# A change to a kernel

A Trainium2 kernel in raw Bass. Each change is traced through the code before it is run; then its result is given, and at the end why.

## The inputs

From the reference program:

~~~python
kernel_name = 'mk_audio_tower_d1_tok_audfeat256_r4_925321'
~~~

The reference program's inputs, by name, type and shape:

~~~text
x: float32 [128, 64, 750]
L0_tok_w: float32 [1, 64]
L0_tok_b: float32 [1]
L0_attn_w_qkv: float32 [192, 64]
L0_attn_b_qkv: float32 [192]
L0_attn_w_proj: float32 [64, 64]
L0_attn_b_proj: float32 [64]
L0_attn_scale: float32 []
L0_attn_riem_scale: float32 []
L0_attn_grassman_scale: float32 []
L0_attn_bn_gamma: float32 [24]
L0_attn_bn_beta: float32 [24]
L0_attn_bn_mean: float32 [24]
L0_attn_bn_var: float32 [24]
L0_attn_conv_w: float32 [8, 24]
L0_attn_conv_b: float32 [8]
L0_ffn_route_id: int32 [64]
L0_ffn_Wi: float32 [128, 64]
L0_ffn_bi: float32 [128]
L0_ffn_Wr: float32 [2, 16, 128, 128]
L0_ffn_br: float32 [2, 16, 128]
L0_ffn_Ws: float32 [2, 1, 128, 128]
L0_ffn_bs: float32 [2, 1, 128]
L0_ffn_Wo: float32 [64, 128]
L0_ffn_bo: float32 [64]
~~~

## The kernel

This version passes the check below. Parts that the changes do not touch are left out, as marked.

~~~python
from contextlib import ExitStack
import numpy as np
import concourse.bass as bass
import concourse.mybir as mybir
F32 = mybir.dt.float32
BF16 = mybir.dt.bfloat16
I32 = mybir.dt.int32
ALU = mybir.AluOpType
ACT = mybir.ActivationFunctionType
AX = mybir.AxisListType
B, C, T = 128, 64, 750
WIN = 8
N = (T + WIN - 1) // WIN
NP = 96
TP = N * WIN
H, D = 8, 8
PAIRS = B // 2
NT, NTAU = 6, 12
HID, EXP, LAYERS = 128, 16, 2
GP = 16
NG = PAIRS // GP
CP = 4
NCH = PAIRS // CP
HALF = TP // 2
LN_EPS = 1e-5
BN_EPS = 1e-5
def raw(ap, offset, pattern):
    return bass.AP(ap.tensor, offset, pattern)
def score_pair(pe, x_g, x_in, ps_score, k, a, n, turn):
    if n % 4 == 0:
        pe.wait_ge(x_in[a][n // 4], 16 * (turn + 1))
    for half in range(2):
        mm = pe.matmul(ps_score[32 * half:32 * half + 32, 0:HALF], k["score_w"][:, n, :],
                       x_g[:, a, n, half * HALF:half * HALF + HALF], start=(n == 0), stop=(n == GP - 1))
    return mm
def constants(nc, p, x_g, x_in, ps_score, k):
    sem = nc.semaphore
    with ExitStack() as ctx:
# ... lines 39 to 44 left out
        mask4 = ctx.enter_context(nc.sbuf_tensor("mask4", [128, 4], F32))
        bn_rows = ctx.enter_context(nc.sbuf_tensor("bn_rows", [128, 4, 24], F32))
        dot_sum = ctx.enter_context(nc.sbuf_tensor("dot_sum", [128, 1], F32))
        w_in = ctx.enter_context(nc.sbuf_tensor("w_in", [128, 4, 64], F32))
        wi_in = ctx.enter_context(nc.sbuf_tensor("wi_in", [128, 64], F32))
        wo_in = ctx.enter_context(nc.sbuf_tensor("wo_in", [64, 128], F32))
        bias_in = ctx.enter_context(nc.sbuf_tensor("bias_in", [35, 128], F32))
        cols = k["cols"]
        tokw, conv2, conv_rows = cols[:, 5:6], cols[:, 24:32], cols[:, 32:56]
        bn_col = cols[:, 8:12].rearrange("p (n v) -> p n v", n=2)
        route_f = ctx.enter_context(nc.sbuf_tensor("route_f", [1, 5, PAIRS], F32))
        ps_t = ctx.enter_context(nc.psum_tensor("ps_t", [128, 2, 512], F32))
        block = ctx.enter_context(nc.Block())
        LOADS = []
        marks = {}
        @block.sync
        def _(sp):
            def load(dst, src):
                sp.dma_start(dst, src).then_inc(param_in, 16)
                LOADS.append(1)
# ... lines 65 to 72 stand in the diff
            load(k["route_in"][:, :], p["route_id"])
            sp.wait_ge(param_in, 16 * len(LOADS))
        n_loads = len(LOADS)
        @block.gpsimd
        def _(pool):
            done = 0
            def step(ins):
                nonlocal done
                done += 1
                ins.then_inc(pool_step, 1)
                pool.wait_ge(pool_step, done)
            def diagonal(view, base, pattern, mult):
                step(pool.affine_select(out=view, in_=view, compare_op=ALU.not_equal, fill=1.0, base=base,
                                        pattern=pattern, channel_multiplier=mult))
            step(pool.memset(k["ident"][:], 0.0))
            step(pool.memset(k["score_w"][:], 0.0))
            diagonal(k["ident"][:], 0, [[-1, 128]], 1)
            for b in range(2):
                diagonal(k["score_w"][64 * b:64 * b + 64], -b, [[-2, GP], [1, 32]], 0)
            marks["score_w"] = done
            for name in ("w_bd", "w_tok", "wi_bd", "delta_q", "mean_w", "pair_sel"):
# ... lines 94 to 100 left out
            for b in range(2):
                q = slice(64 * b, 64 * b + 64)
                step(pool.memset(k["mean_w"][q, q], 1.0 / C))
# ... lines 104 to 118 left out
        def _(dve):
# ... lines 120 to 130 left out
            step(dve.tensor_scalar(bn_rows[:, 3, :], bn_rows[:, 3, :], BN_EPS, None, ALU.add))
            step(dve.tensor_scalar(bn_col[:, :, 1], bn_col[:, :, 1], BN_EPS, None, ALU.add))
            marks["bn"] = done
            dve.wait_ge(act_step, 2)
            step(dve.reciprocal(bn_rows[:, 3, :], bn_rows[:, 3, :]))
            step(dve.reciprocal(bn_col[:, :, 1], bn_col[:, :, 1]))
            step(dve.tensor_tensor(bn_rows[:, 0, :], bn_rows[:, 0, :], bn_rows[:, 3, :], ALU.mult))
            step(dve.tensor_tensor(bn_col[:, :, 0], bn_col[:, :, 0], bn_col[:, :, 1], ALU.mult))
            step(dve.tensor_tensor(bn_rows[:, 2, :], bn_rows[:, 2, :], bn_rows[:, 0, :], ALU.mult))
            step(dve.tensor_tensor(bn_rows[:, 1, :], bn_rows[:, 1, :], bn_rows[:, 2, :], ALU.subtract))
            step(dve.tensor_tensor(conv_rows, conv_rows, bn_rows[:, 1, :], ALU.mult))
            step(dve.tensor_reduce(dot_sum[:], conv_rows, AX.X, ALU.add))
            step(dve.tensor_tensor(k["conv_const"], k["conv_const"], dot_sum[:], ALU.add))
            step(dve.tensor_scalar(k["conv1"], k["conv1"], bn_col[:, 0, 0:1], cols[:, 6:7], ALU.mult, ALU.mult))
            step(dve.tensor_scalar(conv2, conv2, bn_col[:, 1, 0:1], cols[:, 7:8], ALU.mult, ALU.mult))
# ... lines 146 to 152 left out
            for b in range(2):
# ... lines 154 to 156 left out
                step(dve.tensor_copy(k["wi_bd"][q, b, :], ps_t[q, 1, 0:128]))
            step(dve.tensor_copy(k["wo_t"][:], ps_t[:, 1, 128:192]))
            step(dve.tensor_copy(k["ffn_bias"][:, 0:35], ps_t[:, 1, 192:227]))
            for l in range(LAYERS):
                step(dve.tensor_copy(k["ffn_w"][:, EXP, l, HID:HID + 1], k["ffn_bias"][:, 32 + l:33 + l]))
                step(dve.tensor_scalar(k["ffn_w"][:, 0:EXP, l, HID], k["ffn_bias"][:, 16 * l:16 * l + 16],
                                       k["ffn_bias"][:, 32 + l:33 + l], None, ALU.add))
# ... lines 164 to 168 left out
            step(dve.tensor_scalar(route_f[:, 3, :], route_f[:, 3, :], -float(EXP), None, ALU.add))
# ... lines 170 to 173 left out
                step(dve.tensor_reduce(k["batch_sel"][:, 64 * b:64 * b + 1], k["ident"][:, b:128:2], AX.X, ALU.add))
                step(dve.tensor_copy(k["batch_sel"][:, 64 * b + 1:64 * b + 64], k["batch_sel"][:, 64 * b:64 * b + 1].broadcast_to([128, 63])))
# ... lines 176 to 194 left out
        def _(act):
# ... lines 196 to 199 left out
            act.activation(bn_rows[:, 3, :], bn_rows[:, 3, :], ACT.Sqrt).then_inc(act_step, 1)
            act.activation(bn_col[:, :, 1], bn_col[:, :, 1], ACT.Sqrt).then_inc(act_step, 1)
        @block.tensor
        def _(pe):
            pe.wait_ge(param_in, 16 * n_loads)
            pe.wait_ge(pool_step, marks["score_w"])
            for s in range(4):
                mm = pe.transpose(ps_t[0:64, 0, s * 128:s * 128 + 128], w_in[:, s, :], k["ident"][:])
            mm = pe.transpose(ps_t[0:64, 1, 0:128], wi_in[:, :], k["ident"][:])
            for s in range(4):
                mm = pe.matmul(ps_t[64:128, 0, s * 128:s * 128 + 128], w_in[:, s, :], k["ident"][:], start=True, stop=True)
            mm.then_inc(pe_step, 1)
            pe.matmul(ps_t[64:128, 1, 0:128], wi_in[:, :], k["ident"][:], start=True, stop=True)
            pe.transpose(ps_t[:, 1, 128:192], wo_in[:, :], k["ident"][0:64, 0:64])
            pe.transpose(ps_t[:, 1, 192:227], bias_in[0:35, :], k["ident"][0:35, 0:35]).then_inc(pe_step, 1)
# ... lines 215 to 218 left out
def load_group(eng, x, x_g, x_in, g, a, used=()):
    rows = x.rearrange("b f t -> (b f) t").rearrange("(n p) t -> p n t", p=128)
    for q in range(GROUP_LOADS):
# ... lines 222 to 224 left out
        eng.dma_start(x_g[:, a, 4 * q:4 * q + 4, 0:T],
                      rows[:, slice(at, at + 4) if isinstance(g, int) else bass.ds(at, 4), :]).then_inc(x_in[a][q], 16)
def pool_windows(nc, x, x_g, x_in, ps_score, tokens, k):
    sem = nc.semaphore
    HP = GP // 2
    with ExitStack() as ctx:
# ... lines 231 to 233 left out
        soft = ctx.enter_context(nc.sbuf_tensor("soft", [64, N // 2, WIN], F32))
# ... lines 235 to 237 left out
        parts = ctx.enter_context(nc.sbuf_tensor("parts", [128, 2, 2, HALF], BF16))
        w_odd = ctx.enter_context(nc.sbuf_tensor("w_odd", [128, 2, TP], F32))
        prod = ctx.enter_context(nc.sbuf_tensor("prod", [128, 2, 2, TP], F32))
        ps_spread = ctx.enter_context(nc.psum_tensor("ps_spread", [128, 4, 512], F32))
        block = ctx.enter_context(nc.Block())
        flat = soft[:].rearrange("p w k -> p (w k)")
# ... lines 244 to 258 left out
        def _(pe):
            def score(a, n, turn):
                mm = score_pair(pe, x_g, x_in, ps_score, k, a, n, turn)
                if n == GP - 1:
                    mm.then_inc(s["scores_done"], 1)
            def group(g, a, twin, has_next):
# ... lines 265 to 268 left out
                for n in range(GP):
                    pe.wait_ge(s["odd_out" if n % 2 else "even_done"], g * HP + n // 2)
                    for half in range(2):
                        for part in range(2):
                            mm = pe.matmul(ps_spread[:, 2 * (n % 2) + half, 0:HALF], k["pair_sel"][:, half, n, :], parts[:, a, part, :],
                                           start=(part == 0), stop=(part == 1))
                    mm.then_inc(s["spread_done"], 1)
# ... lines 276 to 280 left out
        def parted(eng, i, a, part):
            if part == "hi":
                eng.wait_ge(s["weights_done"], i + 1)
                eng.activation(parts[0:64, a, 0, :], flat, ACT.Copy).then_inc(s["hi_done"], 1)
            if part == "rest":
                eng.wait_ge(s["hi_done"], i + 1)
                eng.tensor_tensor(rest[:], flat, parts[0:64, a, 0, :], ALU.subtract).then_inc(s["rest_done"], 1)
            if part == "mid":
                eng.wait_ge(s["rest_done"], i + 1)
                eng.activation(mid[:], rest[:], ACT.Copy).then_inc(s["mid_done"], 1)
                eng.wait_ge(s["mid_done"], i + 1)
                eng.activation(parts[64:128, a, 0, :], mid[:], ACT.Copy).then_inc(s["mid_moved"], 1)
# ... lines 293 to 296 left out
        def _(act):
            def softmax(i, a, part):
                if part == 0:
                    if not (isinstance(i, int) and i == 0):
                        act.wait_ge(s["scores_done"], i)
                    act.activation(flat, ps_score[:, 0:HALF], ACT.Identity, bias=k["tok_bias"]).then_inc(s["scores_out"], 1)
# ... lines 303 to 309 left out
            def group(g, a, twin, has_next):
                for n in range(HP):
# ... lines 312 to 314 left out
                    act.activation(halves(w_odd[:, n % 2, :]), ps_spread[:, 2:4, 0:HALF], ACT.Copy).then_inc(s["odd_out"], 1)
# ... lines 316 to 326 left out
        def _(pool):
            def group(g, a, twin, has_next):
                for n in range(HP):
                    pool.wait_ge(s["odd_out"], g * HP + n + 1)
# ... lines 331 to 346 left out
        def _(dve):
            def softmax(i, part):
# ... lines 349 to 355 left out
                if part == 1:
                    dve.wait_ge(s["exps"], i + 1)
                    dve.tensor_reduce(stat[:, 1, :], soft[:], AX.X, ALU.add).then_inc(s["sums_done"], 1)
# ... lines 359 to 365 left out
            def odd(g, n):
                dve.wait_ge(s["odd_done"], g * HP + n + 1)
                pooled(g, 2 * n + 1, 1, prod[:, 1, n % 2, :]).then_inc(s["odd_pooled"], 1)
# ... lines 369 to 383 left out
def span(c, n):
    return slice(c * n, c * n + n) if isinstance(c, int) else bass.ds(c * n, n)
def two_stages(eng, count, first, second, order):
    def both(c, a, n):
        for stage, part in order:
            if stage:
                second(part, c, a, n)
            else:
                first(part, c + 1, 1 - a, n + a)
    def alone(stage, which, c, a, n):
        for s, part in order:
            if s == which:
                stage(part, c, a, n)
    alone(first, 0, 0, 0, 0)
    with eng.Fori(0, count // 2 - 1) as n:
        both(2 * n, 0, n)
        both(2 * n + 1, 1, n)
    both(count - 2, 0, count // 2 - 1)
    alone(second, 1, count - 1, 1, count // 2 - 1)
def staggered(eng, count, stages):
    last = max(lag for lag, _ in stages)
    def edge(c):
        for lag, part in stages:
            if 0 <= c - lag < count:
                part(c - lag, (c - lag) % 2)
    peeled = max(2, last + last % 2)
    for c in range(peeled):
        edge(c)
    with eng.Fori(peeled // 2, count // 2) as twice:
        for parity in range(2):
            for lag, part in stages:
                part(2 * twice + parity - lag, (parity - lag) % 2)
    for c in range(count, count + last):
        edge(c)
def later(c, behind):
    return not isinstance(c, int) or c >= behind
def centre(nc, x_cm, xc, rstd_t, width, k, o_cm=None):
    sem = nc.semaphore
    tag = "c1_" if o_cm is not None else "c0_"
    with ExitStack() as ctx:
        names = "added proj_done mean_done centered squared var_done std_done rstd_done turned"
        s = {n: ctx.enter_context(sem(tag + n)) for n in names.split()}
        sq = ctx.enter_context(nc.sbuf_tensor(tag + "sq", [128, 2, CP, width], F32))
# ... lines 427 to 430 left out
        ps_var = ctx.enter_context(nc.psum_tensor(tag + "var", [width, 512], F32))
        ps_turn = ctx.enter_context(nc.psum_tensor(tag + "turn", [128, 512], F32))
        block = ctx.enter_context(nc.Block())
        W = CP * width
        def part_of(t, c):
            return t[:, span(c, CP), 0:width]
        def rows(bank):
            return bank.rearrange("p (r m) -> p r m", r=CP)
        @block.tensor
        def _(pe):
            def proj(c, a):
                if later(c, 2):
                    pe.wait_ge(s["added"], c - 1)
                pe.matmul(ps_proj[:, a, 0:W], k["w_bd"][:, 3, :], part_of(o_cm, c), start=True, stop=True).then_inc(s["proj_done"], 1)
            def mean(c, a):
# ... lines 446 to 448 left out
                pe.matmul(ps_mean[:, a, 0:W], k["mean_w"][:], part_of(x_cm, c), start=True, stop=True).then_inc(s["mean_done"], 1)
            def variance(c, a):
                pe.wait_ge(s["squared"], c + 1)
                for r in range(CP):
                    col = (c * CP + r) * 2
                    mm = pe.matmul(ps_var[:, slice(col, col + 2) if isinstance(c, int) else bass.ds(col, 2)], sq[:, a, r, :],
                                   k["mean_w"][:, 0:128:64], start=True, stop=True)
                mm.then_inc(s["var_done"], 1)
            staggered(pe, NCH, ([(0, proj)] if o_cm is not None else []) + [(1, mean), (3, variance)])
            pe.wait_ge(s["rstd_done"], 1)
            pe.transpose(ps_turn[:, 0:width], rstd[:], k["ident"][0:width, 0:width]).then_inc(s["turned"], 1)
        @block.scalar
        def _(act):
            def square(c, a):
# ... lines 463 to 465 left out
                act.activation(sq[:, a], part_of(xc, c), ACT.Square).then_inc(s["squared"], 1)
            staggered(act, NCH, [(0, square)])
            act.wait_ge(s["var_done"], NCH)
            act.activation(std[:], ps_var[:, 0:B], ACT.Sqrt, bias=k["ln_eps"][0:width, 0:1]).then_inc(s["std_done"], 1)
        @block.vector
        def _(dve):
            def add(c, a):
                dve.wait_ge(s["proj_done"], c + 1)
                dve.scalar_tensor_tensor(out=part_of(x_cm, c), in0=rows(ps_proj[:, a, 0:W]), scalar=k["proj_bias"],
                                         in1=part_of(x_cm, c), op0=ALU.add, op1=ALU.add).then_inc(s["added"], 1)
            def subtract(c, a):
# ... lines 477 to 479 left out
                dve.tensor_tensor(part_of(xc, c), part_of(x_cm, c), rows(ps_mean[:, a, 0:W]), ALU.subtract).then_inc(s["centered"], 1)
# ... lines 481 to 485 left out
            dve.reciprocal(rstd[:], std[:]).then_inc(s["rstd_done"], 1)
            dve.wait_ge(s["turned"], 1)
            dve.tensor_copy(rstd_t[:, 0:width], ps_turn[:, 0:width])
def mask_rstd(pool, rstd_t, rstd_of, rstd_done, masked, width, k):
    def mask(c, a):
        if later(c, 2):
            pool.wait_ge(rstd_done, c - 1)
# ... lines 493 to 495 left out
def project(nc, xc, rstd_t, gram, v_dram, top_dram, k):
    sem = nc.semaphore
    with ExitStack() as ctx:
        masked = ctx.enter_context(sem("masked"))
        rstd_done = ctx.enter_context(sem("rstd_done"))
        xn_done = ctx.enter_context(sem("xn_done"))
# ... lines 502 to 506 left out
        stored = [ctx.enter_context(sem(f"stored{a}")) for a in range(2)]
        rstd_of = ctx.enter_context(nc.sbuf_tensor("rstd_of", [128, 2, CP, NP], F32))
        xn = ctx.enter_context(nc.sbuf_tensor("xn", [128, 2, CP, NP], F32))
        tok = ctx.enter_context(nc.sbuf_tensor("tok", [96, 2, CP, 2, 192], F32))
        ps_rstd = ctx.enter_context(nc.psum_tensor("ps_rstd", [128, 512], F32))
        ps_tok = ctx.enter_context(nc.psum_tensor("ps_tok", [96, CP, 512], F32))
        ps_gram = ctx.enter_context(nc.psum_tensor("ps_gram", [128, 512], F32))
        block = ctx.enter_context(nc.Block())
        W = CP * NP
        def flat(view):
            return view.rearrange("p r m -> p (r m)")
        @block.sync
        def _(sp):
            def store(c, a):
                sp.wait_ge(tok_out, CP * (c + 1))
                sp.dma_start(v_dram[bass.ds(c * 2 * CP, 2 * CP)].rearrange("b m f -> m b f"),
                             tok[:, a].rearrange("p r b f -> p (r b) f")[:, :, 128:192]).then_inc(stored[a], 16)
                sp.dma_start(top_dram[bass.ds(c * 2 * CP, 2 * CP)].rearrange("b m f -> m b f"),
                             tok[0:8, a].rearrange("p r b f -> p (r b) f")[:, :, 0:128]).then_inc(stored[a], 16)
# ... lines 526 to 532 left out
        def _(pe):
            def spread(c, a):
                pe.wait_ge(masked, c + 1)
                pe.wait_ge(xn_done, c)
                pe.matmul(ps_rstd[:, 0:W], k["batch_sel"][:], flat(rstd_of[:, a]), start=True, stop=True).then_inc(rstd_done, 1)
# ... lines 538 to 544 left out
            def grams(c, a):
                pe.wait_ge(gram_out, c)
                pe.wait_ge(tok_out, CP * (c + 1))
                for r in range(CP):
                    for b in range(2):
                        for j in range(4):
                            rows = tok[0:N, a, r, b, 32 * j:32 * j + 32]
                            mm = pe.matmul(ps_gram[32 * j:32 * j + 32, 64 * r + 32 * b:64 * r + 32 * b + 32], rows, rows,
# ... lines 553 to 568 left out
        def _(dve):
            def normed(c, a):
                dve.wait_ge(rstd_done, c + 1)
                if later(c, 2):
                    dve.wait_ge(tok_done, CP * (c - 1))
                    dve.wait_ge(xn_kept, c - 1)
                dve.tensor_tensor(xn[:, a], xc[:, span(c, CP), :], ps_rstd[:, 0:W].rearrange("p (r m) -> p r m", r=CP),
                                  ALU.mult).then_inc(xn_done, 1)
            def rows_out(c, a):
                if later(c, 2):
                    dve.wait_ge(stored[a], 16 * (c - a))
                    dve.wait_ge(gram_done, c - 1)
                for r in range(CP):
                    dve.wait_ge(tok_done, CP * c + r + 1)
                    dve.tensor_tensor(tok[:, a, r].rearrange("p b f -> p (b f)"), ps_tok[:, r, 0:384],
                                      k["bias_row"][:].rearrange("p b f -> p (b f)"), ALU.add).then_inc(tok_out, 1)
            staggered(dve, NCH, [(0, normed), (1, rows_out)])
def orthogonalise(nc, p, gram, m_t, top_dram, xn, q_cm, k_cm, k):
    sem = nc.semaphore
    KH = 2 * H
    with ExitStack() as ctx:
        top_in = ctx.enter_context(sem("top_in"))
        aug_zero = ctx.enter_context(sem("aug_zero"))
        turned = ctx.enter_context(sem("turned"))
# ... lines 593 to 601 left out
        wr_in = ctx.enter_context(nc.sbuf_tensor("wr_in", [128, LAYERS, EXP + 1, HID], F32))
        aug = ctx.enter_context(nc.sbuf_tensor("aug", [128, KH, D, 3 * D], F32))
        top = ctx.enter_context(nc.sbuf_tensor("top", [128, D, KH, D], F32))
        rows = ctx.enter_context(nc.sbuf_tensor("head_rows", [128, KH, D, D], F32))
# ... lines 606 to 611 left out
        rs = ctx.enter_context(nc.sbuf_tensor("rs", [128, KH, D], F32))
# ... lines 613 to 616 left out
        ps_turn = ctx.enter_context(nc.psum_tensor("ps_turn", [128, 8, 512], F32))
# ... lines 618 to 620 left out
        def _(sp):
            sp.dma_start(top[:].rearrange("p n k d -> p (n k d)"), top_dram.rearrange("b m f -> b (m f)")).then_inc(top_in, 16)
            for l in range(LAYERS):
                sp.dma_start(wr_in[:, l, EXP, :], p["Ws"][l, 0]).then_inc(experts_in[l], 16)
                sp.dma_start(wr_in[:, l, 0:EXP, :], p["Wr"][l].rearrange("e o i -> o e i")).then_inc(experts_in[l], 16)
# ... lines 626 to 631 left out
        def _(act):
            def queries_keys(c, a):
                for s, out in enumerate((q_cm, k_cm)):
                    act.wait_ge(qk_done, 2 * c + s + 1)
                    act.activation(out[:, span(c, CP), :], ps_turn[:, 4 + 2 * a + s, 0:CP * NP].rearrange("p (r m) -> p r m", r=CP),
                                   ACT.Identity, bias=k["qkv_bias"][:, s:s + 1]).then_inc(qk_out, 1)
            act.wait_ge(top_in, 16)
            act.activation(aug[:, :, :, 2 * D:3 * D], top[:].rearrange("p n k d -> p k d n"), ACT.Copy).then_inc(top_turned, 1)
            staggered(act, NCH, [(0, queries_keys)])
            act.wait_ge(dve_step, DIAG_STEP)
            act.activation(rs[:], diag[:], ACT.Sqrt).then_inc(roots, 1)
            for n, (l, lo, hi) in enumerate(EXPERT_BANKS):
                act.wait_ge(experts_done, n + 1)
                act.activation(k["ffn_w"][:, lo:hi, l, 0:HID], ps_turn[:, 4 + n % 4, 0:HID * (hi - lo)].rearrange("p (e f) -> p e f", f=HID),
                               ACT.Copy).then_inc(experts_out, 1)
        @block.vector
        def _(dve):
# ... lines 649 to 660 left out
            for n in range(2):
                dve.wait_ge(turned, n + 1)
# ... lines 663 to 719 left out
        def _(pe):
            for e in range(D):
                for g in range(4):
                    mm = pe.matmul(ps_turn[:, e // 4, 128 * (e % 4):128 * (e % 4) + 128], gram[:, :, 8 * g + e], k["ident_g"][:, g, :],
                                   start=(g == 0), stop=(g == 3))
                if e % 4 == 3:
                    mm.then_inc(turned, 1)
            def queries_keys(c, a):
                if later(c, 2):
                    pe.wait_ge(qk_out, 2 * (c - 1))
                for s in range(2):
                    pe.matmul(ps_turn[:, 4 + 2 * a + s, 0:CP * NP], k["w_bd"][:, s, :], xn[:, span(c, CP), :], start=True, stop=True).then_inc(qk_done, 1)
            staggered(pe, NCH, [(0, queries_keys)])
            pe.wait_ge(qk_out, 2 * NCH)
            for n, (l, lo, hi) in enumerate(EXPERT_BANKS):
# ... lines 735 to 740 left out
                if lo == EXP:
                    pe.matmul(bank, wr_in[:, l, EXP, :], k["ident"][:], start=True, stop=False)
                    mm = pe.matmul(bank, k["ident"][:], k["ident"][:], start=False, stop=True)
                else:
                    pe.matmul(bank, k["ident"][:], k["ffn_w"][:, EXP:EXP + 1, l, 0:HID].broadcast_to([128, hi - lo, HID]),
                              start=True, stop=False, skip_group_check=True)
                    for e in range(lo, hi):
                        mm = pe.matmul(bank[:, HID * (e - lo):HID * (e - lo) + HID], wr_in[:, l, e, :], k["ident"][:],
                                       start=False, stop=True, skip_group_check=True)
                mm.then_inc(experts_done, 1)
            pe.wait_ge(dve_step, marks["m"])
            for d in range(D):
                mm = pe.transpose(ps_turn[:, 2 + d // 4, 128 * (d % 4):128 * (d % 4) + 128],
                                  m_sum[:, d].rearrange("p b h e -> p (b h e)"), k["ident"][:])
                if d % 4 == 3:
                    mm.then_inc(m_turned, 1)
EXPERT_BANKS = [(l, EXP, EXP + 1) for l in range(LAYERS)] + [(l, e, e + 4) for l in range(LAYERS) for e in range(0, EXP, 4)]
DIAG_STEP = 2 + 6 * (D - 1) + 1
def attend(nc, q_cm, k_cm, m_t, o_cm, v_dram, k):
    sem = nc.semaphore
    N2 = 2 * N
    with ExitStack() as ctx:
# ... lines 763 to 766 left out
        def sb(name, shape):
            return ctx.enter_context(nc.sbuf_tensor(name, shape, F32))
# ... lines 769 to 783 left out
        ps_dot = ctx.enter_context(nc.psum_tensor("ps_dot", [128, 2, 512], F32))
        ps_a = ctx.enter_context(nc.psum_tensor("ps_a", [128, 3, 512], F32))
        ps_x = ctx.enter_context(nc.psum_tensor("ps_x", [128, 512], F32))
        ps_b = ctx.enter_context(nc.psum_tensor("ps_b", [128, 512], F32))
        ps_o = ctx.enter_context(nc.psum_tensor("ps_o", [128, 512], F32))
# ... lines 789 to 797 left out
        def _(sp):
            def load(i, a):
                if not isinstance(i, int):
                    sp.wait_ge(s["v_ready"], i - 1)
                for b in range(2):
                    src = v_dram[span(2 * i + b, 1)].rearrange("b (mj mi t) f -> mi mj (b t f)", mi=2, t=NT)
                    for mi in range(2):
                        sp.dma_start(v_rep[64 * mi:64 * mi + 64, a, b, :], src[mi].unsqueeze(0).broadcast_to([8, 8, NT * C])).then_inc(v_in[a], 16)
# ... lines 806 to 812 left out
        def _(pool):
            def build(i, a, n):
                pool.tensor_tensor(m_blk[:, a], m_t[:, span(i, 1), :].broadcast_to([128, 16, D]),
                                   k["mask16"][:].unsqueeze(2).broadcast_to([128, 16, D]), ALU.mult).then_inc(s["m_ready"], 1)
# ... lines 817 to 824 left out
                for mi in range(2):
                    pool.tensor_tensor(k_mix[:, a, :, mi], key[:, NT * mi:NT * mi + NT].unsqueeze(2).broadcast_to([128, NT, H, 8]),
                                       k["conv1"].unsqueeze(1).unsqueeze(3).broadcast_to([128, NT, H, 8]), ALU.mult).then_inc(s["keys_ready"], 1)
# ... lines 828 to 832 left out
                for b in range(2):
                    mm = pool.tensor_tensor(v_blk[:, a, b].rearrange("p t (o d) -> p (t o) d", o=H),
                                            v_rep[:, a, b].rearrange("p (t o d) -> p (t o) d", o=H, t=NT),
                                            k["vmask"][:].rearrange("p t o -> p (t o)").unsqueeze(2).broadcast_to([128, NT * H, D]), ALU.mult)
                mm.then_inc(s["v_ready"], 1)
# ... lines 838 to 844 left out
        def _(pe):
# ... lines 846 to 850 left out
            def soft(prev, a, part):
                if part == 0:
                    pe.wait_ge(s["max_done"], prev + 1)
                    for b in range(2):
                        mm = pe.transpose(ps_x[0:N, 128 * b:128 * b + 128], top[:, N * b:N * b + N], k["ident"][:])
                    mm.then_inc(s["max_turned"], 1)
                if part == 1:
                    pe.wait_ge(s["max_ready"], prev + 1)
                    for mi in range(2):
                        for b in range(2):
                            mm = pe.matmul(ps_b[64 * mi:64 * mi + 64, N * b:N * b + N], top_e[:, b].rearrange("p o m -> p (o m)"),
                                           k["ident"][0:N, 0:N], start=True, stop=True)
                    mm.then_inc(s["max_spread"], 1)
                if part == 2:
                    pe.wait_ge(s["exp_done"], prev + 1)
                    pe.wait_ge(s["v_ready"], prev + 1)
                    pe.wait_ge(s["out_done"], prev)
# ... lines 868 to 872 left out
                    for n in range(2):
                        for b in range(2):
                            mm = pe.matmul(ps_o[64 * b:64 * b + 64, NP:NP + N], k["den_w"][:, n, :], sums[:, n, N * b:N * b + N],
                                           start=(n == 0), stop=(n == 1))
                    mm.then_inc(s["av_done"], 1)
            def step(i, a, has_prev, has_next):
# ... lines 879 to 882 left out
                for g in range(6):
# ... lines 884 to 886 left out
                    for t in (2 * j, 2 * j + 1):
                        mm = pe.matmul(ps_dot[:, g % 2, N2 * (t % 2):N2 * (t % 2) + N2],
                                       k_blk[:, a, mi * NT + t].rearrange("p k h m -> p (k h m)"), q_z[:, a, :], start=True, stop=True)
                    mm.then_inc(s["dots_done"], 1)
# ... lines 891 to 898 left out
                for j in range(3):
                    for t in (2 * j, 2 * j + 1):
                        mm = pe.matmul(ps_a[:, j, N2 * (t % 2):N2 * (t % 2) + N2], k_mix[:, a, t].rearrange("p q o m -> p (q o m)"),
                                       q_z[:, a, :], start=(t % 2 == 0), stop=False, skip_group_check=True)
                    if j == 2:
                        mm.then_inc(s["keys_used"], 1)
                    for mi in range(2):
                        pe.wait_ge(s["squared"], 6 * i + 2 * j + mi + 1)
                        mm = pe.matmul(ps_a[64 * mi:64 * mi + 64, j, 0:2 * N2], k["mix_w"][:], sq[:, 2 * j + mi, :],
                                       start=False, stop=True, skip_group_check=True)
                mm.then_inc(s["mixed"], 1)
# ... lines 910 to 917 left out
        def _(act):
            def turned_out(i, a):
                act.wait_ge(s["kt_done"], i + 1)
                if not (isinstance(i, int) and i < 2):
                    act.wait_ge(s["turned_ready"], i - 1)
                act.activation(k_turn[:, a, :], ps_x[:, 256:256 + NP], ACT.Copy).then_inc(s["kt_out"], 1)
            def shift_out(prev):
                act.wait_ge(s["max_spread"], prev + 1)
                act.wait_ge(s["sub_done"], prev)
                act.activation(shift[:], ps_b[:, 0:N2], ACT.Identity, bias=k["conv_const"]).then_inc(s["max_out"], 1)
            def exps(prev):
                act.wait_ge(s["sub_done"], prev + 1)
                act.activation(prob[:], prob[:], ACT.Exp, bias=k["conv_const"]).then_inc(s["exp_done"], 1)
# ... lines 931 to 947 left out
        def _(dve):
            def queries(i, a):
                if not (isinstance(i, int) and i < 2):
                    dve.wait_ge(s["keys_used"], i - 1)
                for b in range(2):
                    q = slice(64 * b, 64 * b + 64)
                    cp = dve.tensor_copy(q_z[q, a, N * b:N * b + N], q_cm[q, span(i, 1), 0:N])
                cp.then_inc(s["q_ready"], 1)
            def maxima(prev):
# ... lines 957 to 964 left out
                dve.tensor_tensor(top_e[:], top16[:, :, 0].unsqueeze(3).broadcast_to([N, 2, H, 8]),
                                  top16[:, :, 1].unsqueeze(3).broadcast_to([N, 2, H, 8]), ALU.max).then_inc(s["max_ready"], 1)
            def output(i):
# ... lines 968 to 970 left out
                dve.tensor_tensor(o_cm[:, span(i, 1), 0:N].rearrange("p i n -> p (i n)"), ps_o[:, 0:N], inv[:], ALU.mult).then_inc(s["out_done"], 1)
            def shifted(prev, first=False):
                dve.wait_ge(s["max_out"], prev + 1)
                dve.wait_ge(s["av_done"], prev)
                dve.tensor_tensor(prob[:].rearrange("p (j t) n -> p j t n", t=2), ps_a[:, :, 0:2 * N2].rearrange("p j (t n) -> p j t n", t=2),
                                  shift[:].unsqueeze(1).unsqueeze(1).broadcast_to([128, 3, 2, N2]), ALU.subtract).then_inc(s["sub_done"], 1)
            def sums_of(prev):
                dve.wait_ge(s["exp_done"], prev + 1)
                dve.tensor_reduce(sums[:, 0, :], prob[:, 0:4, :].rearrange("p t n -> p n t"), AX.X, ALU.add)
                dve.tensor_tensor(sums[:, 1, :], prob[:, 4, :], prob[:, 5, :], ALU.add).then_inc(s["sum_done"], 1)
# ... lines 981 to 987 left out
                    if has_prev == "two":
                        output(i - 2)
                    sums_of(i - 1)
            dve.memset(q_z[:], 0.0).then_inc(s["q_zero"], 1)
            dve.wait_ge(s["q_zero"], 1)
            queries(0, 0)
            step(0, 0, False, True)
            step(1, 1, True, True)
            with dve.Fori(1, (PAIRS) // 2 - 1) as twice:
                i = twice * 2
                step(i, 0, "two", True)
                step(i + 1, 1, "two", True)
            step(PAIRS - 2, 0, "two", True)
            step(PAIRS - 1, 1, "two", False)
            maxima(PAIRS - 1)
            shifted(PAIRS - 1)
            output(PAIRS - 2)
            sums_of(PAIRS - 1)
            output(PAIRS - 1)
LAYER_BANKS = (4, 5, 1, 2)
# ... lines 1008 to 1028 stand in the diff
        def _(sp):
            def store(c, a):
# ... lines 1031 to 1145 stand in the diff
            return ctx.enter_context(nc.sbuf_tensor(name, shape, dt))
        cols = sb("cols", [128, 56])
        k = {
            "ident": sb("ident", [128, 128]), "ident_g": sb("ident_g", [128, 4, 128]),
                        "mean_w": sb("mean_w", [128, 128]), "w_bd": sb("w_bd", [128, 4, 128]), "w_tok": sb("w_tok", [128, 2, 192]),
            "pair_mask": sb("pair_mask", [128, PAIRS]), "batch_sel": sb("batch_sel", [128, 128]),
            "wi_bd": sb("wi_bd", [128, 2, HID]), "wo_t": sb("wo_t", [128, C]), "mask16": sb("mask16", [128, 16]),
            "delta_q": sb("delta_q", [128, 16, 8]), "delta": sb("delta", [128, 8]), "hmask": sb("hmask", [128, 8]),
# ... lines 1154 to 1160 stand in the diff
        tokens = sb("tokens", [128, PAIRS, NP])
        v_dram = nc.dram_tensor("v_rows", (B, NP, C), F32).ap()
        top_dram = nc.dram_tensor("top_rows", (B, D, 2 * C), F32).ap()
        with ExitStack() as first:
            x_g = first.enter_context(nc.sbuf_tensor("x_g", [128, 2, GP, TP], F32))
            k["score_w"] = first.enter_context(nc.sbuf_tensor("score_w", [128, GP, 32], F32))
            k["pair_sel"] = first.enter_context(nc.sbuf_tensor("pair_sel", [128, 2, GP, 128], BF16))
            ps_score = first.enter_context(nc.psum_tensor("ps_score", [64, 512], F32))
            x_in = [[first.enter_context(nc.semaphore(f"x_in{a}{q}")) for q in range(GROUP_LOADS)] for a in range(2)]
            constants(nc, p, x_g, x_in, ps_score, k)
            pool_windows(nc, p["x"], x_g, x_in, ps_score, tokens, k)
        with nc.sbuf_tensor("q_cm", [128, PAIRS, NP], F32) as q_cm, nc.sbuf_tensor("k_cm", [128, PAIRS, NP], F32) as k_cm, \
                nc.sbuf_tensor("m_t", [128, PAIRS, D], F32) as m_t, nc.sbuf_tensor("rstd_t", [128, NP], F32) as rstd_t:
            with nc.sbuf_tensor("gram", [128, B, 32], F32) as gram:
                with nc.sbuf_tensor("xc", [128, PAIRS, NP], F32) as xc:
                    centre(nc, tokens, xc, rstd_t, NP, k)
                    project(nc, xc, rstd_t, gram, v_dram, top_dram, k)
                    orthogonalise(nc, p, gram, m_t, top_dram, xc, q_cm, k_cm, k)
            attend(nc, q_cm, k_cm, m_t, q_cm, v_dram, k)
            centre(nc, tokens, k_cm, rstd_t, N, k, q_cm)
            feed_forward(nc, tokens, k_cm, rstd_t, out, k)
def laid_out(given):
    g = {name.replace("L0_", "").replace("attn_", "").replace("ffn_", ""): np.asarray(a) for name, a in given.items()}
    def col(a):
        return np.asarray(a).reshape(-1, 1)
    def by_head(a):
        return np.tile(np.repeat(a, 8, axis=0), (2, 1))
    wide = np.repeat(np.asarray(g["conv_w"]).T[H:3 * H], 8, axis=0)
    columns = [
        np.tile(g["b_qkv"].reshape(3, C).T, (2, 1)),
        np.tile(col(g["b_proj"]), (2, 1)),
        np.repeat(col(g["tok_b"]), 128, axis=0),
        np.tile(col(g["tok_w"]), (2, 1)),
        np.repeat(col(g["scale"]), 128, axis=0),
        np.repeat(np.concatenate([col(g["riem_scale"]), col(g["grassman_scale"])]), 64, axis=0),
# ... lines 1196 to 1208 stand in the diff
        "biases": np.concatenate([g["br"].reshape(-1, HID), g["bs"].reshape(-1, HID), g["bi"].reshape(1, HID)]),
        "route_id": g["route_id"].reshape(1, PAIRS),
    }
def kernel(**inputs):
    import numpy as _np
    import concourse.bacc as _bacc
    from concourse import mybir as _mybir
    from concourse.bass_utils import run_bass_kernel_spmd as _run
    nc = _bacc.Bacc("TRN2", target_bir_lowering=False, num_devices=1)
    arrays, p = {}, {}
    for name, a in laid_out(inputs).items():
        a = _np.ascontiguousarray(a)
        arrays[f"in_{name}_dram"] = a
        p[name] = nc.dram_tensor(f"in_{name}_dram", a.shape, _mybir.dt.from_np(a.dtype), kind="ExternalInput").ap()
    out = nc.dram_tensor("out_0_dram", (B, N, C), F32, kind="ExternalOutput").ap()
    audio_layer(nc, p, out)
    r = _run(nc, [arrays], core_ids=[0])
    return r.results[0]["out_0_dram"]
~~~

## The check

Each version is built for the chip and then run in the instruction-level simulator with its race detector on. The run must end, and the outputs must be finite and agree with the reference within bounds. A version can fail by a data race, a semaphore race, a deadlock, NaN or inf, wrong values, a read of memory that it has not written, or a refusal by the build. The simulator fills memory that was never written with NaN and refuses most reads of bytes that still belong to an earlier tile.

## Change 1, to the kernel above

~~~diff
--- before.py
+++ after.py
@@ -65,8 +65,7 @@
             load(cols[:], p["columns"])
             load(w_in[:], p["square"])
             load(k["bias_row"][:].rearrange("n b f -> n (b f)"), raw(p["rows"], 0, [[0, NP], [1, 2 * 3 * C]]))
-            load(k["bo_row"][:].rearrange("n b f -> n (b f)"), raw(p["rows"], 2 * 3 * C, [[0, N], [1, 2 * C]]))
-            load(bn_rows[:].rearrange("p n f -> p (n f)"), raw(p["rows"], 2 * 4 * C, [[0, 128], [1, 4 * 3 * H]]))
+            load(bn_rows[:].rearrange("p n f -> p (n f)"), raw(p["rows"], 2 * 3 * C, [[0, 128], [1, 4 * 3 * H]]))
             load(wi_in[:, :], p["Wi"])
             load(wo_in[:, :], p["Wo"])
             load(bias_in[:, :], p["biases"])
@@ -1008,21 +1007,22 @@
 def feed_forward(nc, h1, xc, rstd_t, out, k):
     sem = nc.semaphore
     with ExitStack() as ctx:
-        names = ("h1_there masked rstd_done xn_done hid_done hid_out sel_done "
-                 "lay_done even_out odd_out out_done row_out")
+        names = ("masked rstd_done xn_done hid_done hid_out sel_done lay_done even_out odd_out "
+                 "wo_done summed turned row_out")
         s = {n: ctx.enter_context(sem("f_" + n)) for n in names.split()}
         stored = [ctx.enter_context(sem(f"out_stored{a}")) for a in range(2)]
         def sb(name, shape):
             return ctx.enter_context(nc.sbuf_tensor(name, shape, F32))
         rstd_of = sb("f_rstd_of", [128, 2, CP, N])
-        h1_of = sb("h1_of", [128, 2, CP, N])
         xn = sb("f_xn", [128, 2, CP, N])
-        hid = sb("hid", [128, 3, CP, 2, N])
+        hid = sb("hid", [128, 3, 2, CP, N])
         w_sel = sb("w_sel", [128, 2, CP, LAYERS, HID + 1])
+        final = sb("final", [128, CP, N])
         rows = sb("rows", [N, 2, CP, 2 * C])
         ps = ctx.enter_context(nc.psum_tensor("ps_f", [128, 8, 512], F32))
         block = ctx.enter_context(nc.Block())
         W = CP * N
+        TURN_BANK, WO_BANK = 0, 6
         def flat(view):
             return view.rearrange("p r m -> p (r m)")
         @block.sync
@@ -1031,115 +1031,111 @@
                 sp.wait_ge(s["row_out"], c + 1)
                 sp.dma_start(out[span(c, 2 * CP)].rearrange("b n f -> n b f"),
                              rows[:, a].rearrange("n r (b f) -> n (r b) f", b=2)).then_inc(stored[a], 16)
-            with sp.Fori(0, (NCH) // 2) as twice:
-                c = twice * 2
-                store(c, 0)
-                store(c + 1, 1)
+            staggered(sp, NCH, [(0, store)])
             for a in range(2):
                 sp.wait_ge(stored[a], 16 * NCH // 2)
         @block.gpsimd
         def _(pool):
             def select(c, a):
-                if not (isinstance(c, int) and c < 2):
-                    for out in (s["even_out"], s["odd_out"]):
-                        pool.wait_ge(out, CP * (c - 1))
+                if later(c, 2):
                     pool.wait_ge(s["rstd_done"], c - 1)
                 pool.tensor_tensor(rstd_of[:, a], rstd_t[:, 0:N].unsqueeze(1).broadcast_to([128, CP, N]),
                                    k["pair_mask"][:, span(c, CP)].unsqueeze(2).broadcast_to([128, CP, N]), ALU.mult).then_inc(s["masked"], 1)
+                if later(c, 2):
+                    for values in (s["even_out"], s["odd_out"]):
+                        pool.wait_ge(values, CP * (c - 1))
                 for r in range(CP):
                     e = pool.value_load(k["route"][0:1, span(c * CP + r, 1)], min_val=0, max_val=EXP)
                     pool.tensor_copy(w_sel[:, a, r].rearrange("p l f -> p (l f)"),
                                      k["ffn_w"][:, bass.ds(e, 1)].rearrange("p e l f -> p (e l f)")).then_inc(s["sel_done"], 1)
-            select(0, 0)
-            select(1, 1)
-            with pool.Fori(1, (NCH) // 2) as twice:
-                c = twice * 2
-                select(c, 0)
-                select(c + 1, 1)
+            staggered(pool, NCH, [(0, select)])
         @block.tensor
         def _(pe):
-            def norm(part, c, a, n):
+            def spread(c, a):
                 pe.wait_ge(s["masked"], c + 1)
-                pe.wait_ge(s["xn_done"], c)
-                pe.matmul(ps[:, 0, 0:W], k["batch_sel"][:], flat(rstd_of[:, a]), start=True, stop=True).then_inc(s["rstd_done"], 1)
-            def hidden(c, r, l):
-                pe.wait_ge(s["odd_out" if r % 2 else "even_out"], CP * c + CP // 2 * l + r // 2 + 1)
-            def layer(l, c, a, rs):
-                for r in rs:
-                    u = l * CP + r
+                if later(c, 3):
+                    pe.wait_ge(s["row_out"], c - 2)
+                if later(c, 1):
+                    pe.wait_ge(s["xn_done"], c)
+                pe.matmul(ps[:, TURN_BANK, 0:W], k["batch_sel"][:], flat(rstd_of[:, a]), start=True, stop=True).then_inc(s["rstd_done"], 1)
+            def hidden(c, a):
+                pe.wait_ge(s["xn_done"], c + 1)
+                pe.wait_ge(s["hid_out"], 2 * c)
+                for b in range(2):
+                    pe.matmul(ps[:, (3, 7)[b], 0:W], k["wi_bd"][:, b, :], flat(xn[:, a]), start=True, stop=True).then_inc(s["hid_done"], 1)
+            def layers(c, a):
+                pe.wait_ge(s["hid_out"], 2 * c + 2)
+                for u in range(2 * CP):
+                    l, r = divmod(u, CP)
+                    values = s["odd_out" if r % 2 else "even_out"]
                     if l == 0:
                         pe.wait_ge(s["sel_done"], CP * c + r + 1)
+                        pe.wait_ge(values, CP * c)
                     else:
-                        hidden(c, r, 0)
-                    pe.wait_ge(s["odd_out" if r % 2 else "even_out"], CP * c + max(u // 2 - 1, 0))
-                    pe.matmul(ps[:, LAYER_BANKS[u % 4], 0:2 * N], w_sel[:, a, r, l, 0:HID], hid[:, l, r].rearrange("p b n -> p (b n)"),
+                        pe.wait_ge(values, CP * c + r // 2 + 1)
+                    pe.matmul(ps[:, LAYER_BANKS[r], 0:2 * N], w_sel[:, a, r, l, 0:HID], hid[:, l, :, r, :],
                               start=True, stop=True).then_inc(s["lay_done"], 1)
-            def layers(part, c, a, n):
-                if part == 0:
-                    pe.wait_ge(s["xn_done"], c + 1)
-                    pe.wait_ge(s["hid_out"], 2 * c)
-                    for b in range(2):
-                        pe.matmul(ps[:, (3, 7)[b], 0:W], k["wi_bd"][:, b, :], flat(xn[:, a]), start=True, stop=True).then_inc(s["hid_done"], 1)
-                if part == 1:
-                    pe.wait_ge(s["hid_out"], 2 * c + 2)
-                    layer(0, c, a, (0, 1))
-                if part == 2:
-                    layer(0, c, a, (2, 3))
-                    layer(1, c, a, range(CP))
-                    pe.wait_ge(s["row_out"], c)
-                    pe.wait_ge(s["h1_there"], c + 1)
-                    for r in range(CP):
-                        hidden(c, r, 1)
-                        o = ps[0:N, 6, 2 * C * r:2 * C * r + 2 * C]
-                        pe.matmul(o, h1_of[:, a, r, :], k["ident"][:], start=True, stop=False, skip_group_check=True)
-                        for b in range(2):
-                            mm = pe.matmul(o[:, C * b:C * b + C], hid[:, 2, r, b, :], k["wo_t"][:], start=False, stop=True, skip_group_check=True)
-                    mm.then_inc(s["out_done"], 1)
-            two_stages(pe, NCH, norm, layers, [(1, 0), (0, 0), (1, 1), (1, 2)])
+            def project_out(c, a):
+                for values in (s["even_out"], s["odd_out"]):
+                    pe.wait_ge(values, CP * (c + 1))
+                pe.wait_ge(s["summed"], c)
+                for b in range(2):
+                    mm = pe.matmul(ps[64 * b:64 * b + 64, WO_BANK, 0:W], k["wo_t"][:], flat(hid[:, 2, b]), start=True, stop=True)
+                mm.then_inc(s["wo_done"], 1)
+            def turn(c, a):
+                pe.wait_ge(s["summed"], c + 1)
+                pe.wait_ge(s["xn_done"], min(c + 3, NCH) if isinstance(c, int) else c + 3)
+                pe.wait_ge(s["row_out"], c)
+                for r in range(CP):
+                    mm = pe.transpose(ps[0:N, TURN_BANK, 2 * C * r:2 * C * r + 2 * C], final[:, r, :], k["ident"][:])
+                mm.then_inc(s["turned"], 1)
+            staggered(pe, NCH, [(1, hidden), (2, project_out), (0, spread), (1, layers), (2, turn)])
         @block.scalar
         def _(act):
-            def layers(part, c, a, n):
-                if part == 0:
-                    act.wait_ge(s["lay_done"], 2 * CP * c)
-                    act.wait_ge(s["hid_done"], 2 * c + 1)
-                    act.activation(hid[:, 0, :, 0, :], ps[:, 3, 0:W].rearrange("p (r n) -> p r n", r=CP), ACT.Relu,
-                                   bias=k["ffn_bias"][:, 34:35]).then_inc(s["hid_out"], 1)
-                    return
-                act.wait_ge(s["out_done"], c)
+            def hidden_out(c, a):
+                act.wait_ge(s["lay_done"], 2 * CP * c)
+                act.wait_ge(s["hid_done"], 2 * c + 1)
+                act.activation(flat(hid[:, 0, 0]), ps[:, 3, 0:W], ACT.Relu, bias=k["ffn_bias"][:, 34:35]).then_inc(s["hid_out"], 1)
+            def even(c, a):
                 for u in range(0, 2 * CP, 2):
                     l, r = divmod(u, CP)
                     act.wait_ge(s["lay_done"], 2 * CP * c + u + 1)
-                    act.activation(hid[:, l + 1, r].rearrange("p b n -> p (b n)"), ps[:, LAYER_BANKS[u % 4], 0:2 * N], ACT.Relu,
+                    if l:
+                        act.wait_ge(s["wo_done"], c)
+                    act.activation(hid[:, l + 1, :, r, :], ps[:, LAYER_BANKS[r], 0:2 * N].rearrange("p (b n) -> p b n", b=2), ACT.Relu,
                                    bias=w_sel[:, a, r, l, HID:HID + 1]).then_inc(s["even_out"], 1)
-            two_stages(act, NCH, None, layers, [(1, 0), (1, 1)])
+            def rows_out(c, a):
+                act.wait_ge(s["turned"], c + 1)
+                if later(c, 2):
+                    act.wait_ge(stored[a], 8 * (c - a))
+                act.activation(rows[:, a].rearrange("p r f -> p (r f)"), ps[0:N, TURN_BANK, :], ACT.Copy).then_inc(s["row_out"], 1)
+            staggered(act, NCH, [(1, hidden_out), (1, even), (2, rows_out)])
         @block.vector
         def _(dve):
-            def norm(part, c, a, n):
+            def hidden_out(c, a):
+                dve.wait_ge(s["lay_done"], 2 * CP * c)
+                dve.wait_ge(s["hid_done"], 2 * c + 2)
+                dve.tensor_scalar(flat(hid[:, 0, 1]), ps[:, 7, 0:W], k["ffn_bias"][:, 34:35], 0.0, ALU.add, ALU.max).then_inc(s["hid_out"], 1)
+            def residual(c, a):
+                dve.wait_ge(s["wo_done"], c + 1)
+                dve.wait_ge(s["turned"], c)
+                dve.scalar_tensor_tensor(out=final[:], in0=ps[:, WO_BANK, 0:W].rearrange("p (r n) -> p r n", r=CP), scalar=k["out_bias"],
+                                         in1=h1[:, span(c, CP), 0:N], op0=ALU.add, op1=ALU.add).then_inc(s["summed"], 1)
+            def normed(c, a):
                 dve.wait_ge(s["rstd_done"], c + 1)
                 if later(c, 2):
                     dve.wait_ge(s["hid_done"], 2 * (c - 1))
-                    dve.wait_ge(s["out_done"], c - 1)
-                dve.tensor_tensor(xn[:, a], xc[:, span(c, CP), 0:N], ps[:, 0, 0:W].rearrange("p (r n) -> p r n", r=CP), ALU.mult).then_inc(s["xn_done"], 1)
-                dve.tensor_copy(h1_of[:, a], h1[:, span(c, CP), 0:N]).then_inc(s["h1_there"], 1)
-            def layers(part, c, a, n):
-                if part == 0:
-                    dve.wait_ge(s["lay_done"], 2 * CP * c)
-                    dve.wait_ge(s["hid_done"], 2 * c + 2)
-                    dve.tensor_scalar(hid[:, 0, :, 1, :], ps[:, 7, 0:W].rearrange("p (r n) -> p r n", r=CP), k["ffn_bias"][:, 34:35], 0.0,
-                                      ALU.add, ALU.max).then_inc(s["hid_out"], 1)
-                    return
-                dve.wait_ge(s["out_done"], c)
+                dve.tensor_tensor(xn[:, a], xc[:, span(c, CP), 0:N], ps[:, TURN_BANK, 0:W].rearrange("p (r n) -> p r n", r=CP),
+                                  ALU.mult).then_inc(s["xn_done"], 1)
+            def odd(c, a):
                 for u in range(1, 2 * CP, 2):
                     l, r = divmod(u, CP)
                     dve.wait_ge(s["lay_done"], 2 * CP * c + u + 1)
-                    dve.tensor_scalar(hid[:, l + 1, r].rearrange("p b n -> p (b n)"), ps[:, LAYER_BANKS[u % 4], 0:2 * N],
+                    if l:
+                        dve.wait_ge(s["wo_done"], c)
+                    dve.tensor_scalar(hid[:, l + 1, :, r, :], ps[:, LAYER_BANKS[r], 0:2 * N].rearrange("p (b n) -> p b n", b=2),
                                       w_sel[:, a, r, l, HID:HID + 1], 0.0, ALU.add, ALU.max).then_inc(s["odd_out"], 1)
-                dve.wait_ge(stored[a], 16 * n)
-                dve.wait_ge(s["out_done"], c + 1)
-                dve.tensor_tensor(rows[:, a], ps[0:N, 6, :].rearrange("p (r f) -> p r f", r=CP),
-                                  k["bo_row"][:].rearrange("p b f -> p (b f)").unsqueeze(1).broadcast_to([N, CP, 2 * C]),
-                                  ALU.add).then_inc(s["row_out"], 1)
-            two_stages(dve, NCH, norm, layers, [(1, 0), (0, 0), (1, 1)])
+            staggered(dve, NCH, [(1, hidden_out), (2, residual), (0, normed), (1, odd)])
 def audio_layer(nc, p, out, debug=None):
     with ExitStack() as ctx:
         def sb(name, shape, dt=F32):
@@ -1154,7 +1150,7 @@
             "mix_w": sb("mix_w", [128, 64]), "cols": cols, "conv1": cols[:, 16:24], "conv_const": cols[:, 12:13],
             "vmask": sb("vmask", [128, NT, H]), "den_w": sb("den_w", [128, 2, 64]), "tok_bias": cols[0:64, 4:5],
             "qkv_bias": cols[:, 0:3], "proj_bias": cols[:, 3:4], "ln_eps": sb("ln_eps", [128, 1]),
-            "bias_row": sb("bias_row", [96, 2, 192]), "bo_row": sb("bo_row", [N, 2, C]),
+            "bias_row": sb("bias_row", [96, 2, 192]), "out_bias": cols[:, 13:14],
             "ffn_w": sb("ffn_w", [128, EXP + 1, LAYERS, HID + 1]), "ffn_bias": sb("ffn_bias", [128, 35]),
             "route_in": sb("route_in", [1, PAIRS], I32), "route": sb("route", [1, PAIRS], I32),
         }
@@ -1196,13 +1192,14 @@
         by_head(col(g["bn_gamma"][0:H])), by_head(col(g["bn_var"][0:H])),
         np.repeat(col(g["bn_gamma"][H:3 * H]), 8, axis=0), np.repeat(col(g["bn_var"][H:3 * H]), 8, axis=0),
         by_head(col(g["conv_b"])),
-        np.zeros((128, 3), np.float32),
+        np.tile(col(g["bo"]), (2, 1)),
+        np.zeros((128, 2), np.float32),
         by_head(g["conv_w"].T[0:H]),
         wide,
         by_head(g["conv_w"]),
     ]
     square = np.concatenate([g["w_qkv"].reshape(3, C, C), g["w_proj"][None]]).transpose(1, 0, 2)
-    rows = [np.tile(g["b_qkv"], 2), np.tile(g["bo"], 2), g["bn_gamma"], g["bn_beta"], g["bn_mean"], g["bn_var"]]
+    rows = [np.tile(g["b_qkv"], 2), g["bn_gamma"], g["bn_beta"], g["bn_mean"], g["bn_var"]]
     return {
         "x": g["x"], "columns": np.concatenate(columns, axis=1), "square": np.tile(square, (2, 1, 1)),
         "rows": np.concatenate(rows).reshape(1, -1), "Wi": g["Wi"], "Wo": g["Wo"], "Wr": g["Wr"], "Ws": g["Ws"],
~~~

### Trace

1. Hunks in order.
   - Loads: `bo_row` load removed; the `bn_rows` offset becomes `2 * 3 * C`.
   - `feed_forward` set-up: semaphores `h1_there` and `out_done` go; `wo_done`, `summed`, `turned` come. `h1_of` is removed. `hid` becomes `[128, 3, 2, CP, N]`, `final` `[128, CP, N]` is added, and banks are named 0 (turn, spread) and 6 (Wo).
   - Sync, Pool, PE, ACT and DVE bodies move to `staggered`. The output is now channel-major in bank 6, gets bias and residual on DVE, is turned through bank 0, and ACT copies it to `rows`.
   - Dictionary: `out_bias` is `cols[:, 13:14]`. `laid_out`: `bo` becomes a column and leaves `rows`.

2. Host layout. Columns are qkv 0-2, proj 3, tok_b 4, tok_w 5, scale 6, riem/grassman 7, bn 8-11, conv_b 12, `bo` 13, zeros 14-15, so conv still starts at 16. `np.tile(col(g["bo"]), (2, 1))` gives 128 rows indexed 64b+f. `rows` now holds 384 floats of b_qkv and then 96 of bn; offset 384 and count 96 end at 480. `n_loads = len(LOADS)` follows the removed load. The left-out constants lines cannot be checked for a write to column 13; no printed line but the load of `cols[:]` writes it.

3. Trips of `staggered` with NCH=16 and last=2: peeled=2, trips t=2..15 in the loop, tail t=16,17. Lag 2 therefore enters the loop with c=0 as a register expression. Does `later` then give a bad wait? `rows_out` waits for `8 * (c - a)`: c=0,a=0 gives 0; c=1,a=1 gives 0; c=2 gives 16; c=14 gives 112, which is seven stores. Spread at c=2 waits `row_out` >= 0. No wait is negative. For lag 1, parity 0 gives c=2*twice-1 and a=1, matching c's parity.

4. PE order at trip t: hidden(t-1), project_out(t-2), spread(t), layers(t-1), turn(t-2). Bank 0 is shared by spread and turn.
   - turn(c) waits `xn_done` >= c+3, so at t=2 it needs three: normed(2) has read the bank. At t=15, c=13 needs 16; at t=16,17 `min` holds it at 16. Reachable.
   - spread(3) waits `row_out` >= 1, so rows_out(0) has read turn(0)'s result. In general spread(t) waits t-2, which covers turn(t-3), the latest before it. spread(0..2) precede any turn.
   - spread(c) also waits `xn_done` >= c, so DVE has left the bank. turn(17-2=15) waits `row_out` >= 15.
   So PE, DVE and ACT accesses to bank 0 are all ordered.

5. Bank 6 and `final`. project_out(c) waits `summed` >= c; residual(c) waits `wo_done` >= c+1. The two matmuls write partitions 0-63 and 64-127, 372 columns, each with `start=True`; the halves are different quadrants, so neither clears the other's bits, and the one increment on the last is enough because the Trainium skill's TensorE page says matmuls complete in program order. `final` is rewritten only after `turned` >= c, while turn(c) waits `summed` >= c+1. Closed.

6. `hid` and the layer banks. Layer 0 of r waits `values` >= 4c: every output of chunk c-1 is out, freeing bank `LAYER_BANKS[r]`. Layer 1 waits 4c + r//2 + 1: r=0 and 1 give 1, r=2 and 3 give 2, exactly the layer-0 output of that r on its engine. It both supplies the input and frees the bank. `hid[:, 1]` is rewritten by chunk c+1 only after `lay_done` 8(c+1)+1. `hid[:, 0]` is rewritten after `lay_done` 8c. `hid[:, 2]` is guarded by `wait_ge(s["wo_done"], c)`, so project_out(c-1) has read it. project_out(c) waits both counters at 4(c+1), all outputs of chunk c.

7. Is `hid_out`, raised by ACT and DVE, ambiguous? layers(c) waits 2c+2. Neither engine can raise for c+1 before `lay_done` reaches 8(c+1), which needs layers(c), so 2c+2 means both halves. Each engine reads its own bank, 3 or 7, and hidden(c) waits 2c.

8. Deadlock search at trip t. DVE order: hidden_out(t-1), residual(t-2), normed(t), odd(t-1). ACT: hidden_out(t-1), even(t-1), rows_out(t-2).
   - hidden(t-1) needs normed(t-1), trip t-1. project_out(t-2) needs outputs and residual(t-3) of trip t-1.
   - residual(t-2) needs project_out(t-2), before spread(t) on PE, and turn(t-3), trip t-1.
   - spread(t) needs rows_out(t-3) of trip t-1 and `masked`. normed(t) follows spread(t).
   - layers(t-1) needs hidden_out, first on both engines. even/odd layer 1 need `wo_done` t-1, already issued.
   - turn(t-2) needs normed(t) and rows_out(t-3); on DVE normed(t) sits before odd(t-1) and waits for nothing from layers(t-1).
   No cycle. In the tail t=16 runs hidden(15), project_out(14), layers(15), turn(14); t=17 runs project_out(15), turn(15). All counts exist.

9. Pool. `rstd_of[a]` is rewritten after `rstd_done` >= c-1, meaning spread(c-2). `w_sel[a]` is rewritten after both outputs reach 4(c-1), so matmuls and bias reads of chunk c-2 are over. Moving the mask before that wait lets spread go sooner. `xn[a]` is guarded by `hid_done` 2(c-1), that is hidden(c-2).

10. Stores. store(c) waits `row_out` c+1. `rows[a]` is rewritten only after all earlier stores of that parity, so each semaphore has one DMA in flight; the DMA page's warning about two sharing one is not met. The end waits 16*16//2 = 128 = eight stores.

11. Values and operands. `wo_t` [128, 64] stationary with `hid[:, 2, b]` [128, 372] gives channel f on partition 64b+f, as do h1 and `out_bias`. The transpose of `final[:, r, :]` [128, 93] fills [93, 128] at column 128r, 512 in all, so ACT's whole-bank read sees only written data. `hid[:, l, :, r, :]` is [128, 2, 93] moving into a 186-column output; `centre` already passes a 3-D moving operand. Its b-then-n order matches the readers' `(b n)` split. The residual op takes one PSUM tensor and one SBUF tensor, within the PSUM page's limit. fp32 is kept. Per partition, 2976 bytes of `h1_of` and 512 of `bo_row` go, 1488 come.

12. Weighing. No race, cycle or wrong index follows from the printed lines. The riskiest new access is turn's write into bank 0, which spread and normed share; `pe.wait_ge(s["xn_done"], min(c + 3, NCH) ...)` and spread's `row_out` wait at `c - 2` close it. What remains is the unseen use of column 13. The forecast is that the version passes.

Verdict before the run: it passes the check (chance of passing: 88 in 100).

### Result

The version passed the check.

## Why change 1 passed

A near version failed with a data race:

~~~text
PsumBankConflict: PSUM bank conflict (core 0): PE WRITE(ps_f) and the earlier Activation READ(ps_f) both use PSUM bank 0, partitions 0-31, and nothing orders them: the earlier instruction is Activation instruction #843 and engine PE is only synchronized with Activation instructions through #842.
Prior Instruction I-4448 : ACT Activation wait:S[out_stored0]>=112 out=[dt.float32@rows_set:[[1024, 94], [1, 512]]] in=[dt.float32@ps_f_set:[[4096, 94], [1, 512]], 0, 1, 0] func=ActivationFunctionType.Copy  update:S[f_row_out]++1
[cut]
~~~

From that version to this one:

~~~diff
--- before.py
+++ after.py
@@ -1086,4 +1086,5 @@
                 pe.wait_ge(s["summed"], c + 1)
                 pe.wait_ge(s["xn_done"], min(c + 3, NCH) if isinstance(c, int) else c + 3)
+                pe.wait_ge(s["row_out"], c)
                 for r in range(CP):
                     mm = pe.transpose(ps[0:N, TURN_BANK, 2 * C * r:2 * C * r + 2 * C], final[:, r, :], k["ident"][:])
~~~

Bank 0 (`TURN_BANK`) holds two results. `spread` writes it for `normed`, and `turn` writes it for ACT's `rows_out`.

While `spread` still runs, its wait `pe.wait_ge(s["row_out"], c - 2)` puts rows_out(t-3) before turn(t-2) in trip t. In the tail no spread is left. Before turn(14), `layers(15)` waits for `hid_out` 32. ACT's `hidden_out(15)` supplies part of that count and stands behind rows_out(13) on ACT.

Before turn(15), the latest ACT results waited for are those of even(15), through `project_out(15)`. ACT issues even(15) before rows_out(14). Only `pe.wait_ge(s["row_out"], c)`, at c=15, makes PE wait for rows_out(14).

The near version lacks that line. Its message names the ACT copy with `S[out_stored0]>=112`, and `8 * (c - a)` gives 112 at c=14, a=0. PE is known to be past ACT #842, likely the last of even(15), but not past #843. The PE write is not printed in full; it is likely turn(15).

The rule, from the PSUM page and the message, is that two engines must not touch one bank and quadrant unordered.

On a chip. No chip run of this version is shown, and a pass in the simulator leaves that open.

The trace in hindsight. The forecast was right. Step 4 decided it: "turn(17-2=15) waits `row_out` >= 15" is the closing wait, though the step did not show that this trip alone depends on it.

Step 5 is false in "372 columns": N = (750 + 7) // 8 = 94, so W is 376. Step 11 is false in "[128, 372]", "[128, 93]", "[93, 128]", "[128, 2, 93]" and "186-column": the values are 376, 94 and 188. Its "2976 bytes of `h1_of`" is 3008 and its "1488" is 1504. None of these changes the ordering.

Step 12 is false where it says that turn's `xn_done` wait and spread's `row_out` wait at `c - 2` close bank 0. The near version has both and fails; turn's own `pe.wait_ge(s["row_out"], c)`, which step 12 leaves out, is what closes it.

Step 2 left open whether unseen lines of `constants` write column 13. The pass makes a harmful write there unlikely.

To carry over. When a software pipeline shares one PSUM bank between two producers, check the tail trips, where one producer's stage has ended and its waits no longer order the other's accesses.
